# A change to a kernel

A Trainium2 kernel in raw Bass. Each change is traced through the code before it is run; then its result is given, and at the end why.

## The inputs

The reference program's inputs, by name, type and shape:

~~~text
x: float32 [6250, 128]
src: int32 [206250]
dst: int32 [206250]
edge_attr_96: float32 [206250, 96]
L0_gnn_W1l: float32 [128, 128]
L0_gnn_b1l: float32 [128]
L0_gnn_W1r: float32 [128, 128]
L0_gnn_b1r: float32 [128]
L0_gnn_a1: float32 [4, 32]
L0_gnn_c1: float32 [128]
L0_gnn_g1: float32 [128]
L0_gnn_be1: float32 [128]
L0_gnn_W2l: float32 [128, 128]
L0_gnn_b2l: float32 [128]
L0_gnn_W2r: float32 [128, 128]
L0_gnn_b2r: float32 [128]
L0_gnn_a2: float32 [4, 32]
L0_gnn_c2: float32 [128]
L0_gnn_g2: float32 [128]
L0_gnn_be2: float32 [128]
L0_gnn_W3l: float32 [128, 128]
L0_gnn_b3l: float32 [128]
L0_gnn_W3r: float32 [128, 128]
L0_gnn_b3r: float32 [128]
L0_gnn_a3: float32 [1, 128]
L0_gnn_c3: float32 [128]
L0_gnn_g3: float32 [128]
L0_gnn_be3: float32 [128]
L1_gnn_u: float32 [64, 64]
L1_gnn_W1: float32 [288, 256]
L1_gnn_b1: float32 [256]
L1_gnn_gamma: float32 [256]
L1_gnn_beta: float32 [256]
L1_gnn_W2: float32 [256, 128]
L1_gnn_b2: float32 [128]
~~~

## The kernel

This version passes the check below. Parts that the changes do not touch are left out, as marked.

~~~python
import concourse.bass as bass
from concourse import mybir
from contextlib import ExitStack
F32 = mybir.dt.float32
I32 = mybir.dt.int32
BF16 = mybir.dt.bfloat16
ALU = mybir.AluOpType
ACT = mybir.ActivationFunctionType
AX = mybir.AxisListType
P = 128
N_NODES = 6250
N_EDGES = 206250
F = 128
HEADS = 4
D_EDGE = 96
D_GRAPH = 64
HIDDEN = 256
N_GRAPHS = 64
LAYERS = 3
EPS = 1e-5
SLOPE = 0.2
BIG = 1e30
TILES = 26
CHUNK = TILES * P
N_CHUNKS = -(-N_EDGES // CHUNK)
E_PAD = N_CHUNKS * CHUNK
LAST_EDGE = N_EDGES - 1 - (N_CHUNKS - 1) * CHUNK
NO_NODE = 100000
GROUPS = [range(a, min(a + 4, TILES)) for a in range(0, TILES, 4)]
NG = len(GROUPS)
PACE = 8
PAUSES = range(PACE, TILES, PACE)
STEPS = sorted({PACE * b - 1 for b in range(1, len(PAUSES) + 1)} | {g[-1] + 1 for g in GROUPS})
SETS = [range(a, b) for a, b in zip([0] + STEPS[:-1], STEPS)]
SET_OF = [m for m, tiles in enumerate(SETS) for t in tiles]
PAUSE_FOR = {t: [m for m, tiles in enumerate(SETS) if max(t - PACE - 1, 0) <= tiles[-1] < t - 1] for t in PAUSES}
SUMS_AT = {2: (0,), 3: (1, 2), 4: (3, 4), 5: (5, 6)}
EA_CUTS = {3: range(0, 9), 4: range(9, 18), 5: range(18, TILES)}
LH = TILES * HEADS
SQ = 32
LP = SQ * HEADS
NB = 5
NROWS = NB * P
ROUNDS = -(-(N_NODES + P) // NROWS)
N_PAD = ROUNDS * NROWS
EMPTY_BASE = N_PAD - P
LAST_P = (N_NODES - (ROUNDS - 1) * NROWS) // NB
assert LAST_P * NB == N_NODES - (ROUNDS - 1) * NROWS
MAX_ITEMS = N_CHUNKS + N_NODES // P
MAX_ITEMS += MAX_ITEMS % 2
MIN_PAIRS, MAX_PAIRS = N_CHUNKS // 2, MAX_ITEMS // 2
assert N_CHUNKS % 2 == 0
XW = F + HEADS
PARTS = 3
M_ALPHA, M_ONE, M_MAX = F, F + HEADS, F + HEADS + 1
MSG = M_MAX + HEADS
C_ACC, C_DEN, C_CNT, C_EA = HEADS, HEADS + F, 2 * HEADS + F, 2 * HEADS + F + 1
ROW_L = C_CNT
ROW = C_EA + D_EDGE
ITEM_DMAS = 4
XL_FREE = NB * 5 * XW
S_FREE = TILES * P
DIGIT = 128
X_BUFS = 4
BLOCKS = ROUNDS * NB
SETUP_ROW_STEPS = 10
TURN_STEPS = 18
RSQRT_BITS = float(0x5F3759DF)
def gnn_program(nc, x, x_t, edges_t, dst_rows, dst, edge_attr, node_id, Wl, bl, Wr, br, att, c, g, be,
                u, W1, b1, gamma, beta, W2, b2, out):
    ctx = ExitStack()
    with ctx:
        def sb(name, shape, dt=F32):
            return ctx.enter_context(nc.sbuf_tensor(name, shape, dt))
        def sem(name):
            return ctx.enter_context(nc.semaphore(name))
        def sems(name, n):
            return [sem(f"{name}{i}") for i in range(n)]
        def scratch(name, shape, dt=F32):
            return nc.dram_tensor(name, shape, dt, kind="Internal").ap()
        xl_tab = [scratch(f"xl_tab{l}", (N_PAD, XW)) for l in range(LAYERS)]
        xr_tab = [scratch(f"xr_tab{l}", (N_PAD, XW)) for l in range(LAYERS)]
        state = [scratch(f"state{l}", (N_PAD, ROW if l == 0 else ROW_L)) for l in range(LAYERS)]
        item_tab = scratch("item_tab", (MAX_ITEMS, 2), I32)
        digit_tab = scratch("digit_tab", (2, N_CHUNKS, CHUNK), BF16)
# ... lines 86 to 121 left out
        edges = sb("edges", [P, 2, 3, TILES], I32)
        idx, dst_e, dst_next = edges[:, :, 0, :], edges[:, :, 1, :], edges[:, :, 2, :]
        dst_r = sb("dst_r", [LP, 2, P], I32)
        node_row = sb("node_row", [P, 2, P])
        xr_w = sb("xr_w", [P, 2, XW])
        xl_g = sb("xl_g", [P, 2, TILES, XW])
        ea = sb("ea", [P, 2, TILES, D_EDGE])
        st_old = sb("st_old", [P, 2, ROW])
# ... lines 130 to 137 left out
        S = sb("S", [P, 2, TILES, P])
        ST = sb("ST", [P, TILES, P])
# ... lines 140 to 169 left out
        def blocks(flat, at, width=F):
            return flat[:, at:at + NB * width].rearrange("p (j f) -> p j f", j=NB)
        s_flat = S[:, :, :, :].rearrange("p a t n -> p (a t n)")
        xl_flat = xl_g[:, :, :, :].rearrange("p a t f -> p (a t f)")
        ea_flat = ea[:, :, :, :].rearrange("p a t f -> p (a t f)")
        msg_flat = msg[:, :, :].rearrange("p t n -> p (t n)")
# ... lines 176 to 226 left out
        b_lr = s_flat[0:PARTS, F:F + b_all].rearrange("a (l s f) -> a l s f", l=LAYERS, s=2)
        b_rest = s_flat[0:PARTS, F + b_all:F + 2 * b_all]
        def b_rest_of(parts):
            return s_flat[0:parts, F + b_all:F + b_all + LAYERS * F].rearrange("p (l f) -> p l f", l=LAYERS)
        b_cut = s_flat[0:PARTS, F + 2 * b_all:F + 4 * b_all].bitcast(BF16)
        all_dst = xl_flat[0:2 * N_CHUNKS, XL_FREE:XL_FREE + CHUNK // 2].bitcast(I32)
        all_digit = msg_flat[0:2 * N_CHUNKS, 0:CHUNK // 2].bitcast(I32)
        all_digits = [s_flat[0:2 * N_CHUNKS, S_FREE + w * (CHUNK // 4):S_FREE + (w + 1) * (CHUNK // 4)].bitcast(BF16) for w in range(2)]
        bn = sb("bn", [P, 8, 2])
        bn_sum = sb("bn_sum", [P, 2, 4])
        PS = ctx.enter_context(nc.psum_tensor("PS", [P, 8, 512], F32))
        flat = PS[:, :, :].rearrange("p b n -> p (b n)")
        zp = [flat[:, b * 1024:(b + 1) * 1024].rearrange("p (t f) -> p t f", t=4)[:, :, 0:XW] for b in range(2)]
        lt_ps = PS[:, 4, 0:P]
        spread_ps = [PS[:, 6 + b, :] for b in range(2)]
        mb_ps = PS[:, 4, P:P + LP]
        agg_ps = PS[:, 5, 0:MSG]
        t_lr_ps = PS[:, 5, 0:2 * XW]
        t_hT_ps = PS[:, 5, 2 * XW:2 * XW + P]
        ea_ps = PS[:, 5, MSG:MSG + D_EDGE]
        sums_ps = PS[:, 5, 0:MSG + D_EDGE]
        hT_ps = flat[:, 0:NROWS]
        eT_ps = flat[0:D_EDGE, 1024:1024 + NROWS]
        out_ps = [flat[:, q * 1024:q * 1024 + NROWS] for q in range(2)]
        weights_in = sem("weights_in")
        consts_in = sem("consts_in")
        ident_zero = sem("ident_zero")
        ident_made = sem("ident_made")
        ones_made = sem("ones_made")
        lohi_in = sem("lohi_in")
        dst_in = sem("dst_in")
        digits_made = sem("digits_made")
        digits_out = sem("digits_out")
        tab_bc = sem("tab_bc")
        table_made = sem("table_made")
        table_out = sem("table_out")
        table_in = sem("table_in")
        setup = sem("setup")
        rows_made = sem("rows_made")
        idx_loaded = sems("idx_loaded", 2)
        item_loaded = sems("item_loaded", 2)
        ea_loaded = sems("ea_loaded", 2)
        ea_read = sem("ea_read")
        state_loaded = sems("state_loaded", 2)
        state_stored = sem("state_stored")
        gathered = sems("gathered", len(SETS) - 1)
        last_gathered = sems("last_gathered", 2)
        spacer = sem("spacer")
        negdst_done = sem("negdst_done")
        flag_done = sems("flag_done", 5)
        spread = sem("spread")
        spread_read = sem("spread_read")
        onehotT_done = sem("onehotT_done")
        onehot_done = sems("onehot_done", NG)
        expanded = sems("expanded", NG)
        z_done = sems("z_done", NG)
        logit_done = sems("logit_done", NG)
        logitT_done = sem("logitT_done")
        runs_done = sem("runs_done")
        open_done = sem("open_done")
        openmax_done = sem("openmax_done")
        carry_done = sem("carry_done")
        carryT_done = sem("carryT_done")
        up_done = sem("up_done")
        segmax_done = sem("segmax_done")
        segmaxT_done = sem("segmaxT_done")
        shifted_done = sem("shifted_done")
        alpha_done = sem("alpha_done")
        msg_done = sems("msg_done", NG)
        agg_done = sem("agg_done")
        merge_step = sem("merge_step")
        dmax_done = sem("dmax_done")
        rescale_done = sem("rescale_done")
        scaled_done = sem("scaled_done")
        item_done = sem("item_done")
        consts_made = sem("consts_made")
        x_loaded = sems("x_loaded", X_BUFS)
        st_loaded = sems("st_loaded", 2)
        n_stored = sems("n_stored", 2)
        ln_step = sem("ln_step")
        n_mean = sem("n_mean")
        n_sq = sem("n_sq")
        n_var = sem("n_var")
        n_std = sem("n_std")
        n_norm = sem("n_norm")
        n_T = sem("n_T")
        n_Tc = sem("n_Tc")
        n_prod = sem("n_prod")
        n_copied = sem("n_copied")
        n_first = sem("n_first")
        logit_step = sem("logit_step")
        n_made = sem("n_made")
        turn_normed = sem("turn_normed")
        turn_xl = sem("turn_xl")
        turn_rest = sem("turn_rest")
        fx_loaded = sems("fx_loaded", 2)
        h_step = sem("h_step")
        h_mean = sem("h_mean")
# ... lines 325 to 344 left out
        out_made = sem("out_made")
        out_stored = sems("out_stored", 2)
        block = ctx.enter_context(nc.Block())
        NODE_STORES = 3
        WEIGHT_DMAS = 5 * LAYERS + 3
        CONST_DMAS = LAYERS + 2 * LAYERS + 8
        LN_STEPS, LOGIT_STEPS, H_STEPS, X1_STEPS, O_STEPS = 5, 4, 4, 3, 2
        stored_value = 16 * NODE_STORES
        def rounds_of(ap, r):
            return ap[bass.ds(r * NROWS, NROWS), :].rearrange("(p j) f -> p j f", j=NB)
        def over_blocks(ap):
            return ap.unsqueeze(1).to_broadcast([P, NB, ap.shape[1]])
        def over_features(ap, n=F):
            return ap.unsqueeze(2).to_broadcast([P, NB, n])
        def by_tile(ap):
            return ap.rearrange("p (h t) -> p t h", h=HEADS)[:, 0:TILES, :]
        class Chain:
            def __init__(self, eng, step_sem, base=0):
                self.eng, self.sem, self.base, self.n = eng, step_sem, base, 0
            def did(self, instruction):
                instruction.then_inc(self.sem, 1)
                self.n += 1
                return self.n
            def link(self, instruction):
                n = self.did(instruction)
                self.eng.wait_ge(self.sem, self.base + n)
        def rounds(eng, lags, step):
            lag = max(lags)
            def steps(i, n):
                step(*[(2 * i + n - a, (n - a) % 2, i + ((n - a) // 2 + 1)) if n >= a and (lag <= n < lag + 2 or n - a < ROUNDS) else None
                       for a in lags])
            pairs = (ROUNDS - lag) // 2
            for n in range(lag):
                steps(0, n)
            with eng.Fori(0, pairs) as i:
                for n in range(lag, lag + 2):
                    steps(i, n)
            for n in range(lag + 2 * pairs, ROUNDS + lag):
                steps(0, n)
        def pipeline(eng, stage, pairs, last_pair, step):
            def item(i, q):
                return q, pairs * (2 * stage) + 2 * i + (q + 1), pairs * stage + i + 1
            def turned(i, q):
                return item(i, q) if stage < LAYERS - 1 else None
            step(None, None, item(0, 0), None)
            step(item(0, 0), None, item(0, 1), None)
# ... lines 391 to 400 left out
        def _(sp):
            def load_x(r):
                sp.dma_start(x_T[r % X_BUFS], x_t[r]).then_inc(x_loaded[r % X_BUFS], 16)
# ... lines 404 to 442 left out
            for at in (N_PAD - 2 * P, N_PAD - P):
                sp.dma_start(state[LAYERS - 1][at:at + P, :], t_new[:, :]).then_inc(table_out, 16)
                for l in range(1, LAYERS):
                    sp.dma_start(xl_tab[l][at:at + P, :], t_new[:, 0:XW]).then_inc(table_out, 16)
            pairs = sp.value_load(pairs_i[0:1, 1:2], min_val=MIN_PAIRS, max_val=MAX_PAIRS)
            last_pair = sp.value_load(pairs_i[0:1, 2:3], min_val=MIN_PAIRS - 1, max_val=MAX_PAIRS - 1)
            def load_round(at):
                r, q, use = at
                sp.dma_start(n_x[q], rounds_of(x, r)).then_inc(fx_loaded[q], 16)
                sp.dma_start(n_st[q][:, :, 0:ROW_L], rounds_of(state[LAYERS - 1], r)).then_inc(st_loaded[q], 16)
                sp.dma_start(n_st[q][:, :, ROW_L:ROW], rounds_of(state[0], r)[:, :, ROW_L:ROW]).then_inc(st_loaded[q], 16)
            def store_round(r):
                q = r % 2
                sp.wait_ge(n_made, r + 1)
                sp.dma_start(rounds_of(xl_tab[0], r), n_lr[q][:, :, 0, :]).then_inc(n_stored[q], 16)
                sp.dma_start(rounds_of(xr_tab[0], r), n_lr[q][:, :, 1, :]).then_inc(n_stored[q], 16)
                sp.wait_ge(n_first, r + 1)
                sp.dma_start(rounds_of(state[0], r), n_new[:, q, :, :]).then_inc(n_stored[q], 16)
            def load_item(k, q, stage, with_window=True):
                ch = sp.value_load(tab[0:1, bass.ds(2 * k, 1)], min_val=0, max_val=N_CHUNKS - 1)
                base = sp.value_load(tab[0:1, bass.ds(2 * k + 1, 1)], min_val=0, max_val=EMPTY_BASE)
                sp.dma_start(edges[:, q, :, :].rearrange("p w t -> p (w t)"), edges_t[bass.ds(ch, 1), :, :].rearrange("a p n -> (a p) n")).then_inc(idx_loaded[q], 16)
                sp.dma_start(dst_r[:, q, :], dst_rows[bass.ds(ch, 1), :, :].rearrange("a r e -> (a r) e")).then_inc(item_loaded[q], 16)
                sp.dma_start(digits[:, q, :], digit_tab[:, bass.ds(ch, 1), :].rearrange("w a e -> w (a e)")).then_inc(item_loaded[q], 16)
                nodes = node_id[bass.ds(base, P)]
                sp.dma_start(node_row[:, q, :], nodes.rearrange("(a p) -> a p", a=1).to_broadcast([P, P])).then_inc(item_loaded[q], 16)
                if with_window:
                    load_window(base, q, stage)
                return base
            def load_window(base, q, stage):
                sp.dma_start(xr_w[:, q, :], xr_tab[stage][bass.ds(base, P), :]).then_inc(item_loaded[q], 16)
            def chunk(k):
                return sp.value_load(tab[0:1, bass.ds(2 * k, 1)], min_val=0, max_val=N_CHUNKS - 1)
            def load_attributes(ch, q, tiles):
                a, b = tiles[0], tiles[-1] + 1
                sp.dma_start(ea[:, q, a:b, :].rearrange("p t f -> p (t f)"),
                             edge_attr[bass.ds(ch, 1), :, a * D_EDGE:b * D_EDGE].rearrange("a p n -> (a p) n")).then_inc(ea_loaded[q], 16)
            def window(k):
                return sp.value_load(tab[0:1, bass.ds(2 * k + 1, 1)], min_val=0, max_val=EMPTY_BASE)
            def store_turned(k, stage, before):
                base = window(k)
                sp.wait_ge(n_copied, before + k + (BLOCKS + 1))
                sp.dma_start(xl_tab[stage + 1][bass.ds(base, P), :], t_lr[:, 0, :]).then_inc(turn_xl, 16)
                sp.dma_start(xr_tab[stage + 1][bass.ds(base, P), :], t_lr[:, 1, :]).then_inc(turn_rest, 16)
                sp.wait_ge(n_made, before + k + (ROUNDS + 1))
                sp.sem_inc(spacer, 1)
                sp.wait_ge(n_first, before + k + (ROUNDS + 1))
                sp.dma_start(state[stage + 1][bass.ds(base, P), :], t_new[:, :]).then_inc(turn_rest, 16)
            windows = []
            for r in range(ROUNDS):
# ... lines 493 to 495 left out
                if r == 0:
                    sp.wait_ge(table_out, 112)
                    sp.dma_start(tab[:, :], item_tab.rearrange("(a k) w -> a (k w)", a=1)).then_inc(table_in, 16)
                    sp.wait_ge(digits_made, 4)
                    sp.sem_inc(spacer, 1)
                    for w in range(2):
                        sp.dma_start(digit_tab[w].rearrange("c (h e) -> (c h) e", h=2), all_digits[w]).then_inc(digits_out, 16)
                if r == 3:
                    sp.wait_ge(table_in, 16)
                    sp.sem_inc(spacer, 1)
                    sp.wait_ge(digits_out, 32)
                    windows.extend(load_item(q, q, 0, with_window=False) for q in range(2))
            for q in range(2):
                sp.wait_ge(n_stored[q], stored_value * (ROUNDS // 2 + 1))
            for stage in range(LAYERS):
                first, turns = stage == 0, stage < LAYERS - 1
                before = pairs * (2 * stage)
                if not first:
                    sp.wait_ge(turn_rest, before * 32 + 32)
                for q in range(2):
                    load_window(windows[q], q, stage)
                    if first:
                        ch = chunk(q)
                        for tiles in EA_CUTS.values():
                            load_attributes(ch, q, tiles)
                sp.dma_start(st_old[:, 0, 0:ROW if first else ROW_L], state[stage][bass.ds(windows[0], P), :]).then_inc(state_loaded[0], 16)
                def item_step(k, q, behind):
                    here, ahead = window(k), window(k + 1)
                    sp.wait_ge(onehot_done[NG - 1], (before + k + 1) * 2)
                    sp.sem_inc(spacer, 1)
                    sp.wait_ge(logit_done[NG - 1], (before + k + 1) * 3)
                    sp.sem_inc(spacer, 1)
                    load_item(k + 2, q, stage)
                    if turns and behind:
                        store_turned(k - 1, stage, before)
                    if first:
                        ch = chunk(k + 2)
                        for m, tiles in enumerate(EA_CUTS.values()):
                            sp.wait_ge(ea_read, k * len(EA_CUTS) + (m + 1))
                            load_attributes(ch, q, tiles)
                    sp.wait_ge(item_done, before + k + 1)
                    sp.dma_start(state[stage][bass.ds(here, P), :], st_new[:, q, 0:ROW if first else ROW_L]).then_inc(state_stored, 16)
                    sp.wait_ge(state_stored, (before + k + 1) * 16)
                    sp.dma_start(st_old[:, 1 - q, 0:ROW if first else ROW_L], state[stage][bass.ds(ahead, P), :]).then_inc(state_loaded[1 - q], 16)
                item_step(0, 0, False)
                item_step(1, 1, True)
# ... lines 542 to 545 left out
                for q in range(2):
# ... lines 547 to 550 left out
                    if turns:
                        sp.wait_ge(onehot_done[NG - 1], (before + k + 1) * 2)
                        sp.sem_inc(spacer, 1)
                        sp.wait_ge(logit_done[NG - 1], (before + k + 1) * 3)
                        sp.sem_inc(spacer, 1)
                        windows.append(load_item(q, q, stage + 1, with_window=False))
                        store_turned(k - 1, stage, before)
                    sp.wait_ge(item_done, before + k + 1)
                    sp.dma_start(state[stage][bass.ds(here, P), :], st_new[:, q, 0:ROW if first else ROW_L]).then_inc(state_stored, 16)
                    if q == 0:
                        sp.wait_ge(state_stored, (before + k + 1) * 16)
                        sp.dma_start(st_old[:, 1, 0:ROW if first else ROW_L], state[stage][bass.ds(ahead, P), :]).then_inc(state_loaded[1], 16)
                if turns:
                    store_turned(k, stage, before)
                sp.wait_ge(state_stored, (before + k + 1) * 16)
            def last_step(ahead, behind):
                if ahead:
                    if behind:
                        sp.wait_ge(x1_ready, behind[0] + 1)
                    load_round(ahead)
            rounds(sp, (0, 2), last_step)
            def out_step(at):
                r, q, use = at
                sp.wait_ge(out_made, r + 1)
                sp.dma_start(rounds_of(out, r), o_out[q]).then_inc(out_stored[q], 16)
            with sp.Fori(0, ROUNDS // 2 - 1) as i:
                for q in range(2):
                    out_step((2 * i + q, q, i + 1))
            out_step((ROUNDS - 2, 0, ROUNDS // 2))
            sp.wait_ge(out_made, ROUNDS)
            sp.dma_start(out[(ROUNDS - 1) * NROWS:N_NODES, :].rearrange("(p j) f -> p j f", j=NB),
                         o_out[1][0:LAST_P, :, :]).then_inc(out_stored[1], 16)
            for q in range(2):
                sp.wait_ge(out_stored[q], 16 * (ROUNDS // 2 + 1))
        @block.gpsimd
        def _(pool):
            pool.memset(ident[:, :], 0.0).then_inc(ident_zero, 1)
            pool.iota(k_col[:, :], [[0, 1]], base=0, channel_multiplier=1,
                      allow_small_or_imprecise_dtypes=True).then_inc(rows_made, 1)
            pool.wait_ge(ident_zero, 1)
            pool.affine_select(out=ident[:, :], in_=ident[:, :], compare_op=ALU.not_equal, fill=1.0, base=0,
                               pattern=[[-1, P]], channel_multiplier=1).then_inc(ident_made, 1)
            pool.wait_ge(table_made, 1)
            pairs = pool.value_load(pairs_i[0:1, 1:2], min_val=MIN_PAIRS, max_val=MAX_PAIRS)
            for stage in range(LAYERS):
                if stage == 0:
                    for q in range(2):
                        pool.wait_ge(n_stored[q], stored_value * (ROUNDS // 2 + 1))
                else:
                    pool.wait_ge(turn_xl, pairs * (2 * stage * 16) + 16)
                pool.sem_inc(spacer, 1)
                with pool.Fori(0, pairs) as i:
                    for q in range(2):
                        pool.wait_ge(idx_loaded[q], (pairs * stage + i + 1) * 16)
                        v = pairs * (2 * stage) + 2 * i + (q + 1)
                        for t in range(TILES):
                            for m in PAUSE_FOR.get(t, ()):
                                pool.wait_ge(gathered[m], v * (16 * len(SETS[m])))
                                pool.sem_inc(spacer, 1)
                            if t % 4 == 0:
                                pool.wait_ge(msg_done[t // 4], v)
                                pool.sem_inc(spacer, 1)
                            pool.indirect_dma_start(xl_g[:, q, t, :], None, xl_tab[stage][:, :],
                                                    bass.IndirectOffsetOnAxis(idx[:, q, t:t + 1], 0))\
                                .then_inc(last_gathered[q] if SET_OF[t] == len(SETS) - 1 else gathered[SET_OF[t]], 16)
        @block.tensor
        def _(pe):
            for g in range(NG):
                pe.sem_inc(msg_done[g], 2)
            pe.wait_ge(ones_made, 1)
            pe.wait_ge(setup, SETUP_ROW_STEPS)
            pe.matmul(flat[:, 0:2 * N_CHUNKS], ones[0:1, :], tab_row[:, :, :].rearrange("a w c -> a (w c)"),
                      start=True, stop=True).then_inc(tab_bc, 1)
            pe.wait_ge(table_made, 1)
            pairs = pe.value_load(pairs_i[0:1, 1:2], min_val=MIN_PAIRS, max_val=MAX_PAIRS)
            last_pair = pe.value_load(pairs_i[0:1, 2:3], min_val=MIN_PAIRS - 1, max_val=MAX_PAIRS - 1)
            pe.wait_ge(ident_made, 1)
            pe.wait_ge(consts_made, 1)
            for r in range(ROUNDS):
                pe.wait_ge(x_loaded[r % X_BUFS], 16 * (r // X_BUFS + 1))
                for j in range(NB):
                    block = r * NB + j
                    if block >= 8:
                        pe.wait_ge(n_copied, block - 7)
                    pe.matmul(PS[:, block % 8, 0:2 * XW], x_T[r % X_BUFS][:, j * P:(j + 1) * P], w_lr[:, 0, :, :].rearrange("p s f -> p (s f)"),
                              start=True, stop=True).then_inc(n_prod, 1)
            pe.wait_ge(consts_made, 2)
            for stage in range(LAYERS):
                def pe_step(opens, closes, begins, turned):
                    def turn_rows():
                        q, v, use = turned
                        pe.wait_ge(turn_normed, v)
                        pe.transpose(t_hT_ps, t_norm[:, :], ident[:, :]).then_inc(n_T, 1)
                    def turn_products():
                        q, v, use = turned
                        pe.wait_ge(n_Tc, v)
                        pe.matmul(t_lr_ps, ones_h[:, :], b_parts[:, stage + 1, :, :].rearrange("a s f -> a (s f)"), start=True, stop=False)
                        pe.matmul(t_lr_ps, t_hT[:, :], w_lr[:, stage + 1, :, :].rearrange("p s f -> p (s f)"), start=False, stop=True)\
                            .then_inc(n_prod, 1)
                    def spread_group(item, g):
                        q, v, use = item
                        if g == 0:
                            pe.wait_ge(negdst_done, v)
                        elif g > 1:
                            pe.wait_ge(spread_read, v * NG - NG + g - 1)
                        a, n = GROUPS[g][0] * P, len(GROUPS[g]) * P
                        pe.matmul(spread_ps[(q + g) % 2][:, 0:n], digit_w[:, :], digits[:, q, a:a + n], start=True, stop=True).then_inc(spread, 1)
                    def expand(g):
                        q, v, use = opens
                        if g == 0:
                            pe.wait_ge(item_loaded[q], use * (16 * ITEM_DMAS))
                        pe.wait_ge(onehotT_done, v * NG - NG + g + 1)
                        if g >= 2:
                            pe.wait_ge(z_done[g - 2], v)
                        for n, t in enumerate(GROUPS[g]):
                            last = pe.matmul(zp[(q + g) % 2][:, n, :], ST[:, t, :], xr_w[:, q, :], start=True, stop=True)
                        last.then_inc(expanded[g], 1)
                    def close(part):
                        q, v, use = closes
                        if part == "rows":
                            pe.wait_ge(logit_done[NG - 1], v * 3)
                            pe.transpose(lt_ps, logit[:, q, :], ident[:, :]).then_inc(logitT_done, 1)
                        if part == "max":
                            pe.wait_ge(segmax_done, v)
                            pe.transpose(mb_ps, seg_max[:, :], ident[:, :]).then_inc(segmaxT_done, 1)
                    def attribute_sums(tiles):
                        q, v, use = closes
                        if tiles[0] == 0:
                            pe.matmul(sums_ps, ones[:, :], zeros[:, :], start=True, stop=False)
                            pe.wait_ge(ea_loaded[q], use * (16 * len(EA_CUTS)))
                            pe.wait_ge(onehot_done[NG - 1], v * 2)
                            pe.wait_ge(runs_done, v)
                        for t in tiles:
                            last = pe.matmul(ea_ps, S[:, q, t, :], ea[:, q, t, :], start=False, stop=False)
                        last.then_inc(ea_read, 1)
                    def sums(g):
                        q, v, use = closes
                        pe.wait_ge(onehot_done[g], v * 2)
                        pe.wait_ge(msg_done[g], v + 2)
                        for t in GROUPS[g]:
                            last = pe.matmul(agg_ps, S[:, q, t, :], msg[:, t, :], start=t == 0 and stage > 0, stop=t == TILES - 1)
                        if g == NG - 1:
                            last.then_inc(agg_done, 1)
                    if closes:
                        close("rows")
                    for g in range(NG):
                        if opens and g == 0:
                            expand(0)
# ... lines 699 to 708 left out
                        elif opens:
                            expand(g)
                            if g + 2 < NG:
                                spread_group(opens, g + 2)
                        if closes and g == 2:
                            close("max")
                        if turned and closes and g == 3:
                            pe.wait_ge(n_copied, turned[1] + BLOCKS)
                        if closes and stage == 0 and g in EA_CUTS:
                            attribute_sums(EA_CUTS[g])
                        if closes:
                            for m in SUMS_AT.get(g - 1, ()):
                                sums(m)
                    if begins:
                        spread_group(begins, 0)
                        spread_group(begins, 1)
                pipeline(pe, stage, pairs, last_pair, pe_step)
            pe.wait_ge(consts_in, 16 * CONST_DMAS)
            for h in range(2):
# ... lines 728 to 766 left out
            def squares_of(y, c):
                for j in range(NB):
                    last = act.activation(n_junk[:, j, :], y[:, j, :], ACT.Square, bias=c[:, 1, j:j + 1], accum_out=c[:, 2, j:j + 1])
                return last
# ... lines 771 to 779 left out
                    def turn_hidden():
                        q, v, use = turned
                        act.wait_ge(n_T, v)
                        act.activation(t_hT[:, :], t_hT_ps, ACT.Relu, bias=be_col[:, stage:stage + 1], scale=g_col[:, stage:stage + 1]).then_inc(n_Tc, 1)
                    def turn_copies():
                        q, v, use = turned
                        act.wait_ge(n_prod, v + BLOCKS)
                        act.wait_ge(turn_xl, v * 16)
                        act.sem_inc(spacer, 1)
                        act.wait_ge(turn_rest, v * 32)
                        act.copy(t_lr[:, :, :].rearrange("p s f -> p (s f)"), t_lr_ps).then_inc(n_copied, 1)
                        act.wait_ge(n_copied, v + BLOCKS)
                        act.copy(t_new[:, C_ACC:C_ACC + F], t_lr[:, 0, 0:F]).then_inc(n_first, 1)
                    def onehot(g):
                        q, v, use = opens
                        n = len(GROUPS[g])
                        if g == 0:
                            act.wait_ge(item_loaded[q], use * (16 * ITEM_DMAS))
                            act.wait_ge(negdst_done, v)
                        for m, t in enumerate(GROUPS[g]):
                            last = act.activation(dist[:, (q + g) % 2, m, :], node_row[:, q, :], ACT.Abs, bias=neg_dst[:, q, t:t + 1])
                        last.then_inc(onehot_done[g], 1)
                        act.wait_ge(onehot_done[g], v * 2 - 1)
                        act.activation(S[:, q, GROUPS[g][0]:GROUPS[g][0] + n, :], dist[:, (q + g) % 2, 0:n, :], ACT.Relu, bias=1.0, scale=-1.0)\
                            .then_inc(onehot_done[g], 1)
                    def penalties():
                        act.wait_ge(flag_done[0], opens[1])
                        act.activation(row_pen[:, 1:P], row_eq[:, 1:P], ACT.Identity, bias=neg_big[:, :], scale=BIG)
                        act.wait_ge(flag_done[3], opens[1])
                        for d in range(2):
                            act.activation(enter_pen[:, d, :], tile_eq[:, d:d + TILES], ACT.Identity, bias=neg_big[:, :], scale=BIG)
                        act.activation(through_pen[:, :, :], through[:, :, :], ACT.Identity, bias=neg_big[:, :], scale=BIG).then_inc(flag_done[4], 1)
                    def onehotT(item, g):
                        q, v, use = item
                        done = v * NG - NG + g + 1
                        n = len(GROUPS[g]) * P
                        act.wait_ge(spread, done)
                        if g >= 2:
                            act.wait_ge(onehotT_done, done - 2)
                        act.activation(distT[:, (q + g) % 2, 0:n], spread_ps[(q + g) % 2][:, 0:n], ACT.Abs, bias=neg_node[:, q:q + 1]).then_inc(spread_read, 1)
                        act.wait_ge(spread_read, done)
                        act.activation(ST[:, GROUPS[g][0]:GROUPS[g][-1] + 1, :].rearrange("p t n -> p (t n)"), distT[:, (q + g) % 2, 0:n], ACT.Relu,
                                       bias=1.0, scale=-1.0).then_inc(onehotT_done, 1)
# ... lines 823 to 916 left out
        def _(dve):
# ... lines 918 to 959 left out
            dve.wait_ge(table_made, 1)
            pairs = dve.value_load(pairs_i[0:1, 1:2], min_val=MIN_PAIRS, max_val=MAX_PAIRS)
            last_pair = dve.value_load(pairs_i[0:1, 2:3], min_val=MIN_PAIRS - 1, max_val=MAX_PAIRS - 1)
            dve.wait_ge(ident_made, 1)
# ... lines 964 to 985 left out
            def mean_of(n, y, c, mean_sem):
                n.link(dve.reduce_sum(c[:, 0, :], y, axis=AX.X))
                dve.tensor_scalar(c[:, 1, :], c[:, 0, :], -1.0 / F, None, ALU.mult).then_inc(mean_sem, 1)
            def variance_of(c, sq_sem, v, var_sem):
                dve.wait_ge(sq_sem, v)
                dve.tensor_scalar(c[:, 3, :], c[:, 2, :], 1.0 / F, EPS, ALU.mult, ALU.add).then_inc(var_sem, 1)
            def normalized(n, to, y, c, std_sem, v):
                dve.wait_ge(std_sem, v)
                n.link(dve.reciprocal(c[:, 5, :], c[:, 4, :]))
                for j in range(NB):
                    last = dve.tensor_scalar(to(j), y[:, j, :], c[:, 1, j:j + 1], c[:, 5, j:j + 1], ALU.add, ALU.mult)
                return last
            def layer_mean(l, at):
                r, q, use = at
                n = Chain(dve, ln_step, r * LN_STEPS)
                dve.wait_ge(st_loaded[q], use * 32)
                n.link(dve.reciprocal(n_rd[:, :, :], n_st[q][:, :, C_DEN:C_DEN + HEADS]))
                n.link(dve.tensor_tensor(out=n_y.rearrange("p j (h f) -> p j h f", h=HEADS),
                                         in0=n_st[q][:, :, C_ACC:C_ACC + F].rearrange("p j (h f) -> p j h f", h=HEADS),
                                         in1=n_rd[:, :, :].unsqueeze(3).to_broadcast([P, NB, HEADS, F // HEADS]), op=ALU.mult))
                n.link(dve.tensor_tensor(out=n_y, in0=n_y, in1=over_blocks(c_b[:, l, :]), op=ALU.add))
                mean_of(n, n_y, n_c, n_mean)
                return n
            def layer_norm(n, l, at):
                r, q, use = at
                v = r + 1
                variance_of(n_c, n_sq, v, n_var)
                normalized(n, lambda j: n_in[q][:, j, :], n_y, n_c, n_std, v).then_inc(n_norm, 1)
                assert n.n == LN_STEPS, n.n
            def node_logits(stage, at):
                r, q, use = at
                n = Chain(dve, logit_step, r * LOGIT_STEPS)
                dve.wait_ge(n_stored[q], use * stored_value)
                dve.sem_inc(spacer, 1)
                for j in range(NB):
                    dve.wait_ge(n_prod, r * NB + j + 1)
                    dve.tensor_tensor(out=n_lr[q][:, j, :, :].rearrange("p s f -> p (s f)"), in0=PS[:, (r * NB + j) % 8, 0:2 * XW],
                                      in1=b_row[:, :, :].rearrange("p s f -> p (s f)"), op=ALU.add).then_inc(n_copied, 1)
                dve.wait_ge(n_copied, (r + 1) * NB)
                lr = n_lr[q]
                n.link(dve.tensor_tensor(out=n_sum, in0=lr[:, :, 0, 0:F], in1=lr[:, :, 1, 0:F], op=ALU.add))
                n.link(dve.scalar_tensor_tensor(n_relu, n_sum, 0.0, over_blocks(att_relu[:, stage, :]), ALU.max, ALU.mult))
                if stage < LAYERS - 1:
                    n.link(dve.reduce_sum(n_rs[:, :, :], n_relu.rearrange("p j (h f) -> p j h f", h=HEADS), axis=AX.X))
                    relu_part = n_rs[:, :, :]
                else:
                    n.link(dve.reduce_sum(n_rs[:, :, 0], n_relu, axis=AX.X))
                    relu_part = over_features(n_rs[:, :, 0], HEADS)
                n.link(dve.tensor_tensor(out=n_m[:, :, :], in0=relu_part, in1=lr[:, :, 0, F:XW], op=ALU.add))
                dve.tensor_tensor(out=n_new[:, q, :, 0:HEADS], in0=n_m[:, :, :], in1=lr[:, :, 1, F:XW], op=ALU.add).then_inc(n_made, 1)
                assert n.n == LOGIT_STEPS, n.n
            def edge_step(stage, opens, closes, begins, turned):
                def prepare():
                    q, v, use = begins
                    dve.wait_ge(item_loaded[q], use * (16 * ITEM_DMAS))
                    dve.sem_inc(spacer, 1)
                    dve.wait_ge(idx_loaded[q], use * 16)
                    dve.tensor_tensor(out=neg_node[:, q:q + 1], in0=neg_p[:, :], in1=node_row[:, q, 0:1], op=ALU.subtract)
                    dve.tensor_scalar(neg_dst[:, q, :], dst_e[:, q, :], -1.0, None, ALU.mult).then_inc(negdst_done, 1)
                def add_transforms(g):
                    q, v, use = opens
                    a, n = GROUPS[g][0], len(GROUPS[g])
                    dve.wait_ge(expanded[g], v)
                    if g < NG - 1:
                        for m in sorted({SET_OF[t] for t in GROUPS[g]}):
                            dve.wait_ge(gathered[m], v * (16 * len(SETS[m])))
                            dve.sem_inc(spacer, 1)
                    else:
                        dve.wait_ge(last_gathered[q], use * (16 * n))
                    dve.tensor_tensor(out=z[:, (q + g) % 2, 0:n, :], in0=zp[(q + g) % 2][:, 0:n, :], in1=xl_g[:, q, a:a + n, :],
                                      op=ALU.add).then_inc(z_done[g], 1)
                def relu_att(g):
                    q, v, use = opens
                    n = len(GROUPS[g])
                    dve.wait_ge(z_done[g], v)
                    dve.scalar_tensor_tensor(am[:, (q + g) % 2, 0:n, :], z[:, (q + g) % 2, 0:n, 0:F], 0.0,
                                             att_relu[:, stage, :].unsqueeze(1).to_broadcast([P, n, F]), ALU.max, ALU.mult)\
                        .then_inc(logit_done[g], 1)
                def sum_heads(g):
                    q, v, use = opens
                    a, n = GROUPS[g][0], len(GROUPS[g])
                    dve.wait_ge(logit_done[g], v * 3 - 2)
                    if stage < LAYERS - 1:
                        s = dve.reduce_sum(relu_logit[:, a * HEADS:(a + n) * HEADS],
                                           am[:, (q + g) % 2, 0:n, :].rearrange("p t (h f) -> p (t h) f", h=HEADS), axis=AX.X)
                    else:
                        s = dve.reduce_sum(relu_logit[:, a:a + n], am[:, (q + g) % 2, 0:n, :], axis=AX.X)
                    s.then_inc(logit_done[g], 1)
                def add_linear(g):
                    q, v, use = opens
                    a, n = GROUPS[g][0], len(GROUPS[g])
                    dve.wait_ge(logit_done[g], v * 3 - 1)
                    if stage < LAYERS - 1:
                        part = relu_logit[:, a * HEADS:(a + n) * HEADS].rearrange("p (t h) -> p t h", h=HEADS)
                    else:
                        part = relu_logit[:, a:a + n].unsqueeze(2).to_broadcast([P, n, HEADS])
                    dve.tensor_tensor(out=by_tile(logit[:, q, :])[:, a:a + n, :], in0=part, in1=z[:, (q + g) % 2, 0:n, F:XW],
                                      op=ALU.add).then_inc(logit_done[g], 1)
                def flags():
                    q, v, use = opens
                    dve.tensor_tensor(out=row_eq[:, 1:P], in0=dst_r[:, q, 1:P], in1=dst_r[:, q, 0:P - 1], op=ALU.is_equal).then_inc(flag_done[0], 1)
                    dve.tensor_tensor(out=seg_last[:, :], in0=dst_e[:, q, :], in1=dst_next[:, q, :], op=ALU.not_equal).then_inc(flag_done[1], 1)
                    dve.tensor_copy(ends[:, :, :], dst_r[:, q, 0:P:P - 1].unsqueeze(2).to_broadcast([P, 2, SQ])).then_inc(flag_done[2], 1)
                    dve.wait_ge(flag_done[2], v * 3 - 2)
                    dve.transpose(ends_T[:, :, :].rearrange("p a t -> p (a t)"), ends[:, :, :].rearrange("p a t -> p (a t)")).then_inc(flag_done[2], 1)
                    dve.wait_ge(flag_done[2], v * 3 - 1)
                    dve.tensor_tensor(out=tile_eq[:, 1:TILES], in0=ends_T[:, 0, 1:TILES], in1=ends_T[:, 1, 0:TILES - 1], op=ALU.is_equal)
                    dve.tensor_tensor(out=tile_one[:, :], in0=ends_T[:, 0, 0:TILES], in1=ends_T[:, 1, 0:TILES], op=ALU.is_equal).then_inc(flag_done[2], 1)
                    dve.wait_ge(flag_done[1], v)
                    dve.tensor_scalar(seg_last[:, TILES - 1:TILES], seg_last[:, TILES - 1:TILES], ident[:, P - 1:P], None, ALU.max)
                    dve.wait_ge(flag_done[2], v * 3)
                    for d in range(2):
                        w = dve.tensor_tensor(out=through[:, d, :], in0=tile_eq[:, d:d + TILES], in1=tile_one[:, :], op=ALU.mult)
                    w.then_inc(flag_done[3], 1)
                def runs():
                    q, v, use = closes
                    dve.wait_ge(logitT_done, v)
                    dve.wait_ge(flag_done[4], v)
                    dve.tensor_tensor_scan(run_up[:, :], row_pen[:, 0:P], lt_ps, -BIG, ALU.add, ALU.max)
                    dve.tensor_tensor_scan(run_down[:, ::-1], row_pen[:, 1:P + 1][:, ::-1], lt_ps[:, ::-1], -BIG, ALU.add, ALU.max)\
                        .then_inc(runs_done, 1)
                def carries():
# ... lines 1108 to 1111 left out
                    dve.wait_ge(open_done, v)
                    dve.tensor_tensor_scan(open_max[:, 0, 1:TILES + 1], through_pen[:, 0, :], run_T[:, 0, 0:TILES], -BIG, ALU.add, ALU.max)
                    dve.tensor_tensor_scan(open_max[:, 1, 1:TILES + 1][:, ::-1], through_pen[:, 1, :][:, ::-1], run_T[:, 1, 0:TILES][:, ::-1], -BIG,
                                           ALU.add, ALU.max).then_inc(openmax_done, 1)
                    dve.wait_ge(openmax_done, v)
                    dve.tensor_tensor(out=carry[:, 0, 0:TILES], in0=open_max[:, 0, 0:TILES], in1=enter_pen[:, 0, :], op=ALU.add)
# ... lines 1118 to 1120 left out
                def maxima():
                    q, v, use = closes
                    dve.wait_ge(carryT_done, v)
                    dve.tensor_tensor_scan(up[:, :], row_pen[:, 0:P], lt_ps, carry_T[:, 0, SQ - 1:SQ], ALU.add, ALU.max).then_inc(up_done, 1)
                    dve.wait_ge(up_done, v)
                    dve.tensor_tensor_scan(seg_max[:, ::-1], row_pen[:, 1:P + 1][:, ::-1], up[:, ::-1], carry_T[:, 1, 0:1], ALU.add, ALU.max)\
                        .then_inc(segmax_done, 1)
                def shift():
                    q, v, use = closes
                    dve.wait_ge(segmaxT_done, v)
                    dve.tensor_tensor(out=shifted[:, :].rearrange("p (t h) -> p t h", h=HEADS), in0=by_tile(logit[:, q, :]),
                                      in1=by_tile(mb_ps), op=ALU.subtract).then_inc(shifted_done, 1)
                    dve.tensor_tensor(out=msg[:, :, M_MAX:MSG], in0=by_tile(mb_ps),
                                      in1=seg_last[:, :].unsqueeze(2).to_broadcast([P, TILES, HEADS]), op=ALU.mult)
                def message(g):
                    q, v, use = closes
                    a, n = GROUPS[g][0], len(GROUPS[g])
                    if g == 0:
                        dve.wait_ge(alpha_done, v)
                    dve.tensor_tensor(out=msg[:, a:a + n, 0:F].rearrange("p t (h f) -> p t h f", h=HEADS),
                                      in0=xl_g[:, q, a:a + n, 0:F].rearrange("p t (h f) -> p t h f", h=HEADS),
                                      in1=msg[:, a:a + n, M_ALPHA:M_ONE].unsqueeze(3).to_broadcast([P, n, HEADS, F // HEADS]),
                                      op=ALU.mult).then_inc(msg_done[g], 1)
                def new_max():
                    q, v, use = closes
# ... lines 1146 to 1152 left out
                    dve.wait_ge(state_loaded[q], use * 16)
                    dve.tensor_tensor(out=st_new[:, q, 0:HEADS], in0=chunk_max[:, :], in1=st_old[:, q, 0:HEADS], op=ALU.max).then_inc(merge_step, 1)
                    dve.wait_ge(merge_step, v * 4)
                    dve.tensor_tensor(out=dmax[:, 0, :], in0=st_old[:, q, 0:HEADS], in1=st_new[:, q, 0:HEADS], op=ALU.subtract)
                    dve.tensor_tensor(out=dmax[:, 1, :], in0=chunk_max[:, :], in1=st_new[:, q, 0:HEADS], op=ALU.subtract).then_inc(dmax_done, 1)
                def new_state():
                    q, v, use = closes
                    dve.wait_ge(rescale_done, v)
                    for w, (row, f) in enumerate(((st_old[:, q, C_ACC:C_CNT], rescale[:, 0, :]), (agg_ps[:, 0:F + HEADS], rescale[:, 1, :]))):
                        dve.tensor_tensor(out=scaled[:, w, 0:F].rearrange("p (h f) -> p h f", h=HEADS),
                                          in0=row[:, 0:F].rearrange("p (h f) -> p h f", h=HEADS),
# ... lines 1164 to 1171 left out
                def turn_norm():
# ... lines 1173 to 1179 left out
                    n.link(dve.tensor_tensor(out=t_y[:, :], in0=t_y[:, :], in1=c_b[:, stage, :], op=ALU.add))
                    dve.sem_inc(spacer, 1)
                    n.link(dve.bn_stats(t_bn[:, :], t_y[:, :]))
                    dve.sem_inc(spacer, 1)
# ... lines 1184 to 1265 left out
            def hidden_mean(at):
                r, q, use = at
                n = Chain(dve, h_step, r * H_STEPS)
                dve.wait_ge(n_norm, r + 1)
                n.link(dve.tensor_tensor(out=n_in[q], in0=n_in[q], in1=over_blocks(g_b[:, :]), op=ALU.mult))
                n.link(dve.tensor_tensor(out=n_in[q], in0=n_in[q], in1=over_blocks(be_b[:, :]), op=ALU.add))
                dve.wait_ge(fx_loaded[q], use * 16)
                n.link(dve.scalar_tensor_tensor(n_h, n_in[q], 0.0, n_x[q], ALU.max, ALU.add))
                mean_of(n, n_h, h_c, h_mean)
                assert n.n == H_STEPS, n.n
            def x1_and_attributes(at):
                r, q, use = at
                n = Chain(dve, x1_step, r * X1_STEPS)
                variance_of(h_c, h_sq, r + 1, h_var)
                n.link(dve.tensor_scalar(n_cnt[:, 0, :], n_st[q][:, :, C_CNT], 1.0, None, ALU.max))
                n.link(dve.reciprocal(n_cnt[:, 1, :], n_cnt[:, 0, :]))
                dve.tensor_tensor(out=n_e[:, :, :], in0=n_st[q][:, :, C_EA:ROW], in1=over_features(n_cnt[:, 1, :], D_EDGE), op=ALU.mult)
                normalized(n, lambda j: n_in[q][:, j, :], n_h, h_c, h_std, r + 1)\
                    .then_inc(x1_ready, 1)
                assert n.n == X1_STEPS, n.n
            def last_step(ahead, behind):
                if ahead:
                    n = layer_mean(LAYERS - 1, ahead)
                if behind:
                    x1_and_attributes(behind)
                if ahead:
                    layer_norm(n, LAYERS - 1, ahead)
                    hidden_mean(ahead)
# ... lines 1294 to 1328 left out
_LAYER = {"Wl": "W{}l", "bl": "b{}l", "Wr": "W{}r", "br": "b{}r", "att": "a{}", "c": "c{}", "g": "g{}", "be": "be{}"}
_LAST = ("u", "W1", "b1", "gamma", "beta", "W2", "b2")
def kernel(**inputs):
# ... lines 1332 to 1336 left out
    def given(name, a):
        arrays[name] = np.ascontiguousarray(a)
        return nc.dram_tensor(name, a.shape, mybir.dt.from_np(a.dtype), kind="ExternalInput").ap()
    def padded(a, rows, value):
        a = np.asarray(a)
        return np.concatenate([a, np.full((rows - a.shape[0],) + a.shape[1:], value, a.dtype)])
    def by_partition(flat):
        return flat.reshape((N_CHUNKS, TILES, P) + flat.shape[1:]).swapaxes(1, 2)
    dst = padded(inputs["dst"], E_PAD + 1, NO_NODE)
    args = {
# ... lines 1347 to 1350 left out
        "dst_rows": given("dst_rows", np.tile(np.pad(dst[0:E_PAD].reshape(N_CHUNKS, TILES, P), ((0, 0), (0, SQ - TILES), (0, 0))), (1, HEADS, 1))),
# ... lines 1352 to 1359 left out
    args["out"] = nc.dram_tensor("out", (N_NODES, F), F32, kind="ExternalOutput").ap()
# ... lines 1361 to 1364 left out
~~~

## The check

Each version is built for the chip and then run in the instruction-level simulator with its race detector on. The run must end, and the outputs must be finite and agree with the reference within bounds. A version can fail by a data race, a semaphore race, a deadlock, NaN or inf, wrong values, a read of memory that it has not written, or a refusal by the build. The simulator fills memory that was never written with NaN and refuses most reads of bytes that still belong to an earlier tile.

## Change 1, to the kernel above

~~~diff
--- before.py
+++ after.py
@@ -28,12 +28,6 @@
 NO_NODE = 100000
 GROUPS = [range(a, min(a + 4, TILES)) for a in range(0, TILES, 4)]
 NG = len(GROUPS)
-PACE = 8
-PAUSES = range(PACE, TILES, PACE)
-STEPS = sorted({PACE * b - 1 for b in range(1, len(PAUSES) + 1)} | {g[-1] + 1 for g in GROUPS})
-SETS = [range(a, b) for a, b in zip([0] + STEPS[:-1], STEPS)]
-SET_OF = [m for m, tiles in enumerate(SETS) for t in tiles]
-PAUSE_FOR = {t: [m for m, tiles in enumerate(SETS) if max(t - PACE - 1, 0) <= tiles[-1] < t - 1] for t in PAUSES}
 SUMS_AT = {2: (0,), 3: (1, 2), 4: (3, 4), 5: (5, 6)}
 EA_CUTS = {3: range(0, 9), 4: range(9, 18), 5: range(18, TILES)}
 LH = TILES * HEADS
@@ -269,8 +263,7 @@
         ea_read = sem("ea_read")
         state_loaded = sems("state_loaded", 2)
         state_stored = sem("state_stored")
-        gathered = sems("gathered", len(SETS) - 1)
-        last_gathered = sems("last_gathered", 2)
+        gathered = [sems(f"gathered{q}_", NG) for q in range(2)]
         spacer = sem("spacer")
         negdst_done = sem("negdst_done")
         flag_done = sems("flag_done", 5)
@@ -602,17 +595,13 @@
                 with pool.Fori(0, pairs) as i:
                     for q in range(2):
                         pool.wait_ge(idx_loaded[q], (pairs * stage + i + 1) * 16)
-                        v = pairs * (2 * stage) + 2 * i + (q + 1)
-                        for t in range(TILES):
-                            for m in PAUSE_FOR.get(t, ()):
-                                pool.wait_ge(gathered[m], v * (16 * len(SETS[m])))
-                                pool.sem_inc(spacer, 1)
-                            if t % 4 == 0:
-                                pool.wait_ge(msg_done[t // 4], v)
-                                pool.sem_inc(spacer, 1)
-                            pool.indirect_dma_start(xl_g[:, q, t, :], None, xl_tab[stage][:, :],
-                                                    bass.IndirectOffsetOnAxis(idx[:, q, t:t + 1], 0))\
-                                .then_inc(last_gathered[q] if SET_OF[t] == len(SETS) - 1 else gathered[SET_OF[t]], 16)
+                        for g, tiles in enumerate(GROUPS):
+                            pool.wait_ge(msg_done[g], pairs * (2 * stage) + 2 * i + (q + 1))
+                            pool.sem_inc(spacer, 1)
+                            for t in tiles:
+                                pool.indirect_dma_start(xl_g[:, q, t, :], None, xl_tab[stage][:, :],
+                                                        bass.IndirectOffsetOnAxis(idx[:, q, t:t + 1], 0))\
+                                    .then_inc(gathered[q][g], 16)
         @block.tensor
         def _(pe):
             for g in range(NG):
@@ -1046,12 +1035,7 @@
                     q, v, use = opens
                     a, n = GROUPS[g][0], len(GROUPS[g])
                     dve.wait_ge(expanded[g], v)
-                    if g < NG - 1:
-                        for m in sorted({SET_OF[t] for t in GROUPS[g]}):
-                            dve.wait_ge(gathered[m], v * (16 * len(SETS[m])))
-                            dve.sem_inc(spacer, 1)
-                    else:
-                        dve.wait_ge(last_gathered[q], use * (16 * n))
+                    dve.wait_ge(gathered[q][g], use * (16 * n))
                     dve.tensor_tensor(out=z[:, (q + g) % 2, 0:n, :], in0=zp[(q + g) % 2][:, 0:n, :], in1=xl_g[:, q, a:a + n, :],
                                       op=ALU.add).then_inc(z_done[g], 1)
                 def relu_att(g):
~~~

### Trace

1. The diff, hunk by hunk.
   - Constants: `PACE`, `PAUSES`, `STEPS`, `SETS`, `SET_OF` and `PAUSE_FOR` are removed.
   - Semaphores: `gathered` (one per set except the last) and `last_gathered` (2) become `gathered[q][g]`, two lists of `NG`.
   - Pool loop: the pauses on `gathered[m]` go. The `msg_done[g]` wait stays, once per group. Each gather into `xl_g[:, q, t, :]` now increments `gathered[q][g]` by 16.
   - DVE `add_transforms`: the per-set waits and the `last_gathered` wait become one wait, `gathered[q][g] >= use * (16 * n)`.
   - No buffer, PSUM bank or tensor shape changes.

2. Constants by hand. `GROUPS` has starts 0, 4, 8, 12, 16, 20, 24, so `NG` = 7 and the last group holds two tiles. The old `STEPS` were 4, 7, 8, 12, 15, 16, 20, 23, 24, 26, giving ten sets. The semaphores were 9 + 2 = 11 and are now 14. The printed declarations come to about 130 semaphores in the old version, and twenty declaration lines are left out. Three more stay under the 256 on the core, of which some are reserved, unless the unseen lines add too many. The names `gathered0_0` to `gathered1_6` do not meet another printed name.

3. Do the counts match? For q = 0, first item, group 0 issues four DMAs of 16, reaching 64; DVE waits for `use * (16 * n)` = 1 * 64. Group 6 reaches 32 and DVE waits for 32. At a middle trip, say use 20, group 3 stands at 1280 on both sides. In a later stage `use = pairs * stage + i + 1` continues across stages, and Pool runs `pairs` trips per q per stage, so the totals agree. With `N_CHUNKS` = 62 and `MAX_ITEMS` = 110, use reaches at most 165, so the largest value is 165 * 64 = 10560. The old shared semaphores could reach 330 * 64 = 21120. The count closes.

4. Can increments of a later item meet the wait of an earlier one? The skill's DMA page warns that two DMAs in flight on one semaphore make an intermediate count meaningless. Within a group the wait takes the full total of all its gathers, so no intermediate count is used. The next item on the same q is v + 2. Its gathers sit behind `pool.wait_ge(msg_done[g], ...)` with value v + 2. PE starts each `msg_done[g]` at 2 and DVE adds 1 per item in `message(g)`, so v + 2 is reached only after item v's message. DVE runs that message after item v's `add_transforms(g)`, which already passed its wait on `gathered[q][g]`. For v = 1 the gathers of v = 3 need 3, that is, item 1's message. Thus every increment of use + 1 follows the wait for use. Splitting the semaphore by q is what keeps item v + 1 off the same semaphore, since its gathers may be in flight alongside item v's.

5. The buffer `xl_g`: could gathers now run ahead and overwrite a slot still read? The readers printed in the edge loop are `add_transforms` and `message`, both on DVE. The same `msg_done[g]` wait covers them for exactly the tiles of group g, because old `t % 4 == 0` meant the start of a group. The increment is attached to the message instruction itself, so it marks completion. The pauses ordered only earlier gathers, never readers. RAW is held by the new wait: `add_transforms(g)` reads `xl_g[:, q, a:a + n, :]`, precisely the tiles counted on that semaphore. `message(g)` follows later on DVE.

6. Which orders went with the removed Pool waits? Pool used to learn of earlier gathers' completion. Does anything need Pool to know? The offsets `idx[:, q, t:t + 1]` are read by the DMAs and rewritten by `load_item(k + 2, ...)` on SP. SP first waits for `logit_done[NG - 1] >= (before + k + 1) * 3`. DVE reaches that third increment after `add_transforms` of every group of that item, each with its full gather wait. All 26 gathers of item k are therefore complete before `edges[:, q]` is rewritten. `idx_loaded[q]` keeps its count: one DMA of 16 per item, next increment only after the item's logits, hence after Pool passed its own wait.

7. Stage boundaries: `xl_tab[stage]` is read by gathers and the stage entry waits on `n_stored` or `turn_xl` are unchanged. Can Pool at stage 1 meet gathers of stage 0 in flight? No: the stage entry wait on `turn_xl` needs every stage-0 item turned first, and the gather semaphore counts follow step 4 across the boundary as well. At the end, the aliases on `xl_g` are used after SP has waited for `state_stored` of all items, which depends on the final messages. The setup aliases `all_dst` from element 3300 cross tile 25 of slot 0 and slot 1; their reads precede the stage-0 `n_stored` waits, as the digit work precedes the node rounds on DVE. Part of that setup is left out, but the diff leaves its order alone.

8. Deadlock: Pool now waits only on `idx_loaded` and `msg_done`. Item v, group g needs the message of item v - 2. That message may need DVE to open item v - 1, whose gathers Pool issued before item v. No wait refers to a later gather, so no cycle forms. The old pauses were extra waits, and removing them cannot add an edge.

9. Outstanding gathers: old code let about 11 be in flight (tiles 23 to 25 plus 0 to 7 of the next item). Now two items, 52 gathers, may be queued. Is the SWDGE ring too small? The skill's hang page names too many descriptors for the 16 KiB per partition carveout as a cause of hangs. With 16 B descriptors that is 1024 in a partition, or 512 with this kernel's `dynamic_dma_scratch_size=8192`. A gather of 128 rows over 16 engines makes about 8 + 1 per engine, so 52 make about 468. If instead all 128 of a gather landed in one ring of 512, four would fill it. The Trainium skill does not say how an indirect DMA is spread or what happens at a full ring, so this remains a risk and not a finding.

10. Instruction neighbours: on Pool, `idx_loaded`, `msg_done`, then a `spacer` increment, as at old t = 0. On DVE, `expanded[g]` and one gather wait precede the add, the same pair as in the old last-group branch. `NG`, `n` and `use` are defined there, and `use * (16 * n)` is the form used for `item_loaded`.

11. Weighing: counts, slot reuse, index reuse and progress all close. The riskiest access is the gather of item v + 2 into `xl_g[:, q]`, closed by `pool.wait_ge(msg_done[g], ...)`. The only open doubt is the unpaced queue depth, which might end in a hang. The forecast is that the version passes.

Verdict before the run: it passes the check (chance of passing: 70 in 100).

### Result

The version passed the check. It also gave the right result on a Trainium2 chip.

## Why change 1 passed

A near version failed with a semaphore race:

~~~text
SemaphoreRace: Pool (I-2598) increments semaphore 125:gathered0 from 64 to 80 and is not ordered after DVE (I-8803)'s wait for it >= 64, which can be met by Pool (I-2503) (incremented it to 16), Pool (I-2506) (incremented it to 32), Pool (I-2509) (incremented it to 48), Pool (I-2512) (incremented it to 64) and also by Pool (I-2506) (incremented it to 32), Pool (I-2509) (incremented it to 48), Pool (I-2512) (incremented it to 64) and this update: on hardware the wait may pass after either.
~~~

From that version to this one:

~~~diff
--- before.py
+++ after.py
@@ -29,10 +29,4 @@
 GROUPS = [range(a, min(a + 4, TILES)) for a in range(0, TILES, 4)]
 NG = len(GROUPS)
-PACE = TILES
-PAUSES = range(PACE, TILES, PACE)
-STEPS = sorted({PACE * b - 1 for b in range(1, len(PAUSES) + 1)} | {g[-1] + 1 for g in GROUPS})
-SETS = [range(a, b) for a, b in zip([0] + STEPS[:-1], STEPS)]
-SET_OF = [m for m, tiles in enumerate(SETS) for t in tiles]
-PAUSE_FOR = {t: [m for m, tiles in enumerate(SETS) if max(t - PACE - 1, 0) <= tiles[-1] < t - 1] for t in PAUSES}
 SUMS_AT = {2: (0,), 3: (1, 2), 4: (3, 4), 5: (5, 6)}
 EA_CUTS = {3: range(0, 9), 4: range(9, 18), 5: range(18, TILES)}
@@ -270,6 +264,5 @@
         state_loaded = sems("state_loaded", 2)
         state_stored = sem("state_stored")
-        gathered = sems("gathered", len(SETS) - 1)
-        last_gathered = sems("last_gathered", 2)
+        gathered = [sems(f"gathered{q}_", NG) for q in range(2)]
         spacer = sem("spacer")
         negdst_done = sem("negdst_done")
@@ -603,15 +596,11 @@
                     for q in range(2):
                         pool.wait_ge(idx_loaded[q], (pairs * stage + i + 1) * 16)
-                        v = pairs * (2 * stage) + 2 * i + (q + 1)
-                        for t in range(TILES):
-                            for m in PAUSE_FOR.get(t, ()):
-                                pool.wait_ge(gathered[m], v * (16 * len(SETS[m])))
-                                pool.sem_inc(spacer, 1)
-                            if t % 4 == 0:
-                                pool.wait_ge(msg_done[t // 4], v)
-                                pool.sem_inc(spacer, 1)
-                            pool.indirect_dma_start(xl_g[:, q, t, :], None, xl_tab[stage][:, :],
-                                                    bass.IndirectOffsetOnAxis(idx[:, q, t:t + 1], 0))\
-                                .then_inc(last_gathered[q] if SET_OF[t] == len(SETS) - 1 else gathered[SET_OF[t]], 16)
+                        for g, tiles in enumerate(GROUPS):
+                            pool.wait_ge(msg_done[g], pairs * (2 * stage) + 2 * i + (q + 1))
+                            pool.sem_inc(spacer, 1)
+                            for t in tiles:
+                                pool.indirect_dma_start(xl_g[:, q, t, :], None, xl_tab[stage][:, :],
+                                                        bass.IndirectOffsetOnAxis(idx[:, q, t:t + 1], 0))\
+                                    .then_inc(gathered[q][g], 16)
         @block.tensor
         def _(pe):
@@ -1047,10 +1036,5 @@
                     a, n = GROUPS[g][0], len(GROUPS[g])
                     dve.wait_ge(expanded[g], v)
-                    if g < NG - 1:
-                        for m in sorted({SET_OF[t] for t in GROUPS[g]}):
-                            dve.wait_ge(gathered[m], v * (16 * len(SETS[m])))
-                            dve.sem_inc(spacer, 1)
-                    else:
-                        dve.wait_ge(last_gathered[q], use * (16 * n))
+                    dve.wait_ge(gathered[q][g], use * (16 * n))
                     dve.tensor_tensor(out=z[:, (q + g) % 2, 0:n, :], in0=zp[(q + g) % 2][:, 0:n, :], in1=xl_g[:, q, a:a + n, :],
                                       op=ALU.add).then_inc(z_done[g], 1)
~~~

The weak place is one semaphore counting gathers of two items at once. `msg_done[g]` starts at 2, so the gathers of item v + 1 may be issued while those of item v are in flight.

In the near version `PACE = TILES` leaves `PAUSES` empty, so Pool never waits on `gathered`, and `gathered[m]` serves both values of q. The message shows DVE's wait for `gathered0` at 64, meant for I-2503, I-2506, I-2509 and I-2512. I-2598 (likely the first gather of the next item, the other q) could stand in for I-2503. The DMA skill page gives the same rule: with two DMAs in flight on one semaphore, early completions of the later one can fill the count.

Here `.then_inc(gathered[q][g], 16)` keeps the next item on other semaphores. Item v + 2, on the same one, is issued only after `pool.wait_ge(msg_done[g], ...)` sees item v's message, which DVE issues after its wait on `gathered[q][g]` for item v. That wait, `use * (16 * n)`, takes the full total: 64 for four tiles, 32 for the last group's two.

The starting kernel shared `gathered` too; its waits `pool.wait_ge(gathered[m], v * (16 * len(SETS[m])))` ordered the items there for the sets of tiles 0 to 22. No pause names the set of tile 23, and the printed lines do not settle what ordered it.

The trace in hindsight. Step 4 decided it: the split by q, and `msg_done` for v + 2.

Step 8, "Pool now waits only on `idx_loaded` and `msg_done`": at stage entry Pool also waits on `n_stored` or `turn_xl`. No cycle follows from these.

Step 2 left about twenty semaphore declaration lines unseen, step 7 part of the setup, and steps 4 to 6 the order of calls in DVE's edge step. The clean run and the right result on the chip settle the queue depth of step 9 and the semaphore space for this input.

To carry over. When pauses between queued gathers are removed, check for each completion semaphore whether the next item's DMAs can increment it while ordered neither after the earlier item's wait nor after the increments that this wait counts. A separate semaphore per buffer slot, with slot reuse ordered after that wait, closes this.
